# A change to a kernel

A Trainium2 kernel in raw Bass. Each change is traced through the code before it is run; then its result is given, and at the end why.

## The inputs

The reference program's inputs, by name, type and shape:

~~~text
x: float32 [16, 256, 1024]
ctx_2048: float32 [16, 256, 1024]
L0_attn_w_q: float32 [1024, 1024]
L0_attn_w_k: float32 [1024, 1024]
L0_attn_w_v: float32 [1024, 1024]
L0_attn_w_o: float32 [1024, 1024]
L0_ffn_A: float32 [8, 64, 1024]
L0_ffn_B: float32 [8, 1024, 64]
L0_ffn_Wr: float32 [8, 1024]
L0_ffn_br: float32 [8]
~~~

## The kernel

This version passes the check below. Parts that the changes do not touch are left out, as marked.

~~~python
from contextlib import ExitStack
import numpy as np
import concourse.bass as bass
from concourse import mybir
F32 = mybir.dt.float32
F16 = mybir.dt.float16
BF16 = mybir.dt.bfloat16
ALU = mybir.AluOpType
ACT = mybir.ActivationFunctionType
AX = mybir.AxisListType
P = 128
NB = 16
T = 256
NT = T // P
D = 1024
DT = D // P
H = 16
HD = D // H
NPAIR = H // 2
GROUP = 128
NG = D // GROUP
BANK = 512
NJ = 3
PVW = HD + 2
E = 8
R = 64
ER = E * R
ERT = ER // P
# ... lines 29 to 31 left out
E_SCALE = 64.0
LN_EPS = 1e-5
# ... lines 34 to 44 left out
IDENT_DONE = 4
# ... lines 46 to 52 left out
    rows = [slice(HD * e, HD * e + HD) for e in range(2)]
# ... lines 54 to 67 left out
def exponentials(act, prob, least):
    act.activation(prob[:, 0:P], prob[:, 0:P], ACT.Exp, scale=-1.0, bias=least[:, 0:1])
    return act.activation(prob[:, P:3 * P], prob[:, P:3 * P], ACT.Exp, scale=-1.0,
                          bias=least[:, 1:2])
def weights_times_values(pe, out, pT, v, h):
    for q, blocks in ((0, ((0, 0),)), (1, ((1, 0), (2, 1)))):
        for b, kt in blocks:
            for i, j in ((1, 0), (0, 1), (0, 0)):
                last = pe.matmul(out[:, q, 0:HD + 1], pT(i, b), v[:, j, kt, h, :],
# ... lines 77 to 79 left out
def program(nc, x, ctx, w_q, w_k, w_v, w_o, A, B, Wr, br, rope_cos, rope_sin, out):
    scratch = nc.dram_tensor("after_self_attention", (NB, T, D), F32, kind="Internal").ap()
    queries = nc.dram_tensor("queries", (NB, NT, P, 2 * D), F16, kind="Internal").ap()
    with ExitStack() as st:
        def sb(name, shape, dt=F32):
            return st.enter_context(nc.sbuf_tensor(name, shape, dt))
        ident = sb("ident", [P, P])
        mask = sb("mask", [P, 2 * P])
        ps_j = [st.enter_context(nc.psum_tensor(f"ps_j{k}", [P, BANK], F32)) for k in range(NJ)]
        ps_s = [st.enter_context(nc.psum_tensor(f"ps_s{k}", [P, BANK], F32)) for k in range(2)]
        ps_t = [st.enter_context(nc.psum_tensor(f"ps_t{k}", [P, BANK], F32)) for k in range(2)]
# ... lines 91 to 100 stand in the diff
    ident, mask = consts
    ps_j, ps_s, ps_t, ps_ob = banks
# ... lines 103 to 114 stand in the diff
    raw = sb("raw", [P, 2, 2, T])
    swp = sb("swp", [P, 2, T])
    qk = sb("qk", [P, 2, 2, T], F16)
    prob = sb("prob", [P, 2, 3 * P])
    halves = sb("halves", [P, 2, 2, 3 * P], F16)
# ... lines 120 to 125 left out
    nothing = sb("nothing", [P, 1])
    minus_half = sb("minus_half", [P, 1])
    NS = 4
    asum = sb("asum", [P, NS, NG])
    scaleW = sb("scaleW", [P, NS, NG])
    high = sb("high", [P, NS, NG], F16)
    low = sb("low", [P, NS, NG])
    thr = sb("thr", [P, NS, 2, NG])
    def staging(name, slots, pairs):
        with ExitStack() as tmp:
            return [tmp.enter_context(nc.sbuf_tensor(f"{n}_{name}", shape, dt)) for n, shape, dt in
# ... lines 137 to 145 left out
    x_t = x.rearrange("b (n p) d -> (b n) p d", p=P)
    scr_t = scratch.rearrange("b (n p) d -> (b n) p d", p=P)
    q_t = queries.rearrange("b n p d -> (b n) p d")
    GP = NB * NPAIR
# ... lines 150 to 176 left out
    def staged(n):
        if n < NQKV:
            stage, below, sign, rows = first_set
# ... lines 180 to 188 stand in the diff
    step_of = {c: g for g, c in extra.items()}
    NM = NT * NB
    x_load, q_load, q_store, stats_at, apply_at, split_at = {}, {}, {}, {}, {}, {}
    for m in range(2, NM):
        g, second = NPAIR * (m // 2 - 1), m % 2
        x_load[max(g + 3 if second else g - 2, -1)] = m
        stats_at[g + 4 if second else g - 1] = ("x", m)
        apply_at[g + 5 if second else g] = ("x", m)
        split_at[g + 5 if second else g + 2] = ("x", m)
    for m in range(NM):
# ... lines 199 to 205 stand in the diff
    split = {c: n for n, c in enumerate(splits)}
    def in_xin(c):
        return c[1] != 1 if c[0] == "x" else c[1] in (NM - 3, NM - 1)
    def tile(c):
# ... lines 210 to 216 stand in the diff
        return place[c] + 1
    with st:
        def sem(name):
            return st.enter_context(nc.semaphore(name))
        consts_done = sem("consts_done")
# ... lines 222 to 226 left out
        low_done = sem("low_done")
        compared = sem("compared")
        signs = sem("signs")
# ... lines 230 to 235 stand in the diff
        q2T_in = sem("q2T_in")
        res_in = [sem(f"res_in{k}") for k in range(2)]
        x1_out = [sem(f"x1_out{k}") for k in range(2)]
        q_out = sem("q_out")
        swapped = [sem(f"swapped{p}") for p in range(2)]
        j_ready = sem("j_ready")
# ... lines 242 to 266 left out
        zeroed = sem("zeroed")
        block = st.enter_context(nc.Block())
        def freed(c):
            if c[0] == "qk":
                return raw_done, c[1] + 1
            k = place[c] % NBANK
            return j_free[k], len([o for o in order[k:place[c] + 1:NBANK] if o[0] != "qk"])
# ... lines 274 to 284 left out
                return w_in[n % NS], 16 * (n // NS + 1)
            return wo_in[n % 2], 16 * ((n - NQKV) // 2 + 1)
        def weights_transposed(n):
# ... lines 288 to 295 stand in the diff
                    sp.wait_ge(signs, n - NS + 1)
                if n >= NQKV + 2:
                    sp.wait_ge(signs, n - 1)
                sp.dma_start(staged(n)[0], mats[m][t * P:t * P + P]) \
# ... lines 300 to 313 left out
            def load_x(m):
                sp.wait_ge(x_lo, split[before(("x", m))] + 1)
                sp.dma_start(xin[:], x_t[m]).then_inc(x_in, 16)
# ... lines 317 to 371 left out
            for to, source in ((cos, rope_cos), (sin, rope_sin)):
                sp.dma_start(to[:], source).then_inc(tables_in, 16)
# ... lines 374 to 381 left out
            for g in range(GEND):
# ... lines 383 to 388 left out
                if g % NPAIR == 2 and NPAIR < g < GEND - NPAIR:
                    transpose_y(g // NPAIR - 1)
                if g - 2 in split_at and split_at[g - 2][0] == "q":
                    store_queries(split_at[g - 2][1])
                if g in q_store:
# ... lines 394 to 399 stand in the diff
                    transpose_probabilities(g - SCORES)
                for n in tiles_at(g, 1) + tiles_at(g, 2):
# ... lines 402 to 408 stand in the diff
                if place[c] >= NBANK:
                    pe.wait_ge(*freed(order[place[c] - NBANK]))
                return bank(c)
            def queries_and_keys(g):
                b, s = g // NPAIR, g % NPAIR
                to = claim(("qk", g, 0))
# ... lines 415 to 421 left out
                split_product(pe, to[:, T:2 * T], lambda i, a: wkT[:, i, a, bass.ts(s, P)],
                              lambda i, a: xT[:, b % 2, i, a, :], DT).then_inc(j_ready, 1)
# ... lines 424 to 429 left out
            def weighted_sums(g):
# ... lines 431 to 437 left out
                for e in range(2):
                    last = weights_times_values(pe, ps_o[:, e],
                                                lambda i, k: probT[:, e, i, k], v, 2 * t + e)
                last.then_inc(o_ready, 1)
            def product_of_values(c):
                b, j = c[1], c[2]
                to = claim(c)
# ... lines 445 to 448 left out
                split_product(pe, to[:], lambda i, a: xT[:, b % 2, i, a, bass.ts(j // 2, P)],
                              lambda i, a: wvT[:, i, a, bass.ts(j % 2, BANK)], DT) \
                    .then_inc(j_ready, 1)
            def out_projection(c):
                b, j = c[1], c[2]
                to = claim(c)
                pe.wait_ge(yT_in, 32 * (b + 1))
                if b == 0 and j == 0:
                    pe.wait_ge(*weights_transposed(4 * DT - 1))
# ... lines 458 to 467 stand in the diff
                    weighted_sums(g - SUMS)
                if g in extra and extra[g][0] == "v":
# ... lines 470 to 473 left out
        def _(act):
            def scaled_rows(n):
                sign, rows = staged(n)[2:]
# ... lines 477 to 482 left out
                for i, scale in ((0, scaleW), (1, low)):
                    for g in range(NG):
                        cols = bass.ts(g, GROUP)
# ... lines 486 to 491 stand in the diff
                    act.wait_ge(*transposed(splits[split[c] - 1]))
                act.activation(xh[:, 0], tile(c), ACT.Copy).then_inc(x_hi, 1)
            def high_values(c):
                b, j = c[1], c[2]
                act.wait_ge(j_ready, ready(c))
                if b > 0:
                    act.wait_ge(o_ready, NPAIR * (b - 1) + 4 * (j % 2) + 4)
                act.activation(v[:, 0, j // 2, bass.ts(j % 2, H // 2), 0:HD],
                               bank(c)[:].rearrange("p (h d) -> p h d", d=HD),
                               ACT.Copy, scale=1.0 / W_SCALE).then_inc(v_hi, 1)
            def high_y(g):
# ... lines 503 to 506 left out
                act.activation(yh[:, :, 0, bass.ts(t, P)], y[:, g % 2], ACT.Copy).then_inc(y_hi, 1)
            def projection(g):
                act.wait_ge(j_ready, ready(("qk", g, 0)))
                if g > 1:
                    act.wait_ge(qk_done, g - 1)
                act.activation(raw[:, g % 2].rearrange("p w n -> p (w n)"), bank(("qk", g, 0))[:],
                               ACT.Copy, scale=1.0 / W_SCALE).then_inc(raw_done, 1)
# ... lines 514 to 526 left out
            for g in range(GEND):
# ... lines 528 to 531 left out
                if g < GP:
                    projection(g)
                for n in tiles_at(g, 0):
                    scaled_rows(n)
                if 0 <= g - SCORES < GP:
# ... lines 537 to 542 stand in the diff
                    scaled_rows(n)
        @block.gpsimd
        def _(pool):
            def reciprocal_root(c):
                pool.wait_ge(ln_stat, 4 * norm[c] + 4)
                pool.tensor_tensor(rstd[:], rstd[:], minus_half[:], ALU.pow).then_inc(ln_pow, 1)
            def low_tile(c):
                pool.wait_ge(x_hi, split[c] + 1)
                pool.tensor_tensor(xh[:, 1], tile(c), xh[:, 0], ALU.subtract).then_inc(x_lo, 1)
            def sines(g):
                pool.wait_ge(swapped[g % 2], 64 * (g // 2 + 1))
                pool.tensor_tensor(swp[:], swp[:],
                                   sin[:].unsqueeze(1).broadcast_to([P, 2, T]), ALU.mult) \
                    .then_inc(sin_done, 1)
            def low_y(g):
                pair = bass.ts(g % NPAIR, P)
                pool.wait_ge(y_hi, g + 1)
                pool.tensor_tensor(yh[:, :, 1, pair], y[:, g % 2], yh[:, :, 0, pair],
                                   ALU.subtract).then_inc(y_lo, 1)
            def low_probabilities(g):
                for e in range(2):
                    pool.wait_ge(prob_hi, 2 * g + e + 1)
                    pool.tensor_tensor(halves[:, e, 1, :], prob[:, e],
                                       halves[:, e, 0, :],
                                       ALU.subtract).then_inc(prob_lo, 1)
            make_identity(pool, ident, mask, consts_done)
            pool.memset(minus_half[:], -0.5).then_inc(zeroed, 1)
            pool.memset(v[:, 0, :, :, HD:HD + 1], 1.0).then_inc(zeroed, 1)
            pool.memset(v[:, 1, :, :, HD:HD + 1], 0.0).then_inc(zeroed, 1)
            pool.wait_ge(zeroed, 3)
            for c in norms[0:3]:
                reciprocal_root(c)
                if c in splits[0:2]:
                    low_tile(c)
            pool.wait_ge(tables_in, 32)
            for g in range(GEND):
                if 0 <= g - SCORES < GP:
                    sines(g - SCORES)
                if 0 <= g - SUMS - 1 < GP:
                    low_y(g - SUMS - 1)
                if g in stats_at:
                    reciprocal_root(stats_at[g])
                if 0 <= g - SCORES < GP:
                    low_probabilities(g - SCORES)
                if g in split_at:
                    low_tile(split_at[g])
        @block.vector
        def _(dve):
# ... lines 591 to 617 left out
            def tile_stats(c):
# ... lines 619 to 624 left out
                for j in range(2):
                    if c[0] == "q":
                        dve.wait_ge(*freed(("o", c[1] // 2, 2 * (c[1] % 2) + j)))
                    dve.bn_stats(stats[:, j, :], tile(c)[:, bass.ts(j, BANK)]).then_inc(ln_stat, 1)
                dve.wait_ge(ln_stat, 4 * n + 2)
                dve.memset(nothing[:], 0.0)
                dve.bn_aggr(mv[:], stats[:]).then_inc(ln_stat, 1)
                dve.wait_ge(ln_stat, 4 * n + 3)
                dve.tensor_scalar(rstd[:], mv[:, 1:2], LN_EPS, divisor * divisor, ALU.add,
                                  ALU.mult).then_inc(ln_stat, 1)
            def norm_apply(c):
# ... lines 636 to 638 left out
                dve.tensor_scalar(tile(c), tile(c), mv[:, 0:1], rstd[:],
                                  ALU.subtract, ALU.mult).then_inc(ln_done, 1)
            def low_values(c):
                b, j = c[1], c[2]
                heads = bass.ts(j % 2, H // 2)
                dve.wait_ge(v_hi, values.index(c) + 1)
                dve.scalar_tensor_tensor(
                    v[:, 1, j // 2, heads, 0:HD],
# ... lines 647 to 652 stand in the diff
                dve.wait_ge(j_ready, ready(c))
                dve.wait_ge(*sum_loaded(m))
                dve.scalar_tensor_tensor(z, bank(c)[:], 1.0 / W_SCALE, z, ALU.mult, ALU.add) \
                    .then_inc(freed(c)[0], 1)
# ... lines 657 to 663 left out
            def rotated(g):
# ... lines 665 to 670 left out
                dve.tensor_tensor(z, z, swp[:], ALU.add).then_inc(rot_done, 1)
# ... lines 672 to 696 left out
            dve.wait_ge(consts_done, IDENT_DONE)
            dve.wait_ge(tables_in, 32)
            for g in range(GEND):
# ... lines 700 to 707 left out
                if g in apply_at:
                    norm_apply(apply_at[g])
                if g in stats_at:
                    tile_stats(stats_at[g])
                for n in tiles_at(g, 1):
# ... lines 713 to 726 stand in the diff
    ps_l = ps_ob[:, 2 * NT * PVW:2 * NT * PVW + NT * E].rearrange("p (n e) -> p n e", n=NT)
    st = ExitStack()
    def sb(name, shape, dt=F32):
        return st.enter_context(nc.sbuf_tensor(name, shape, dt))
    def sem(name):
        return st.enter_context(nc.semaphore(name))
    x_t = scratch.rearrange("b (n p) d -> b p n d", p=P)
    q_t = queries.rearrange("b n p d -> b p n d")
    ctx_t = ctx.rearrange("b (n p) d -> b p n d", p=P)
    out_t = out.rearrange("b (n p) d -> b p n d", p=P)
    GP = NB * NPAIR
    SUMS = 3
    FIRST, SECOND = range(DT // 2), range(DT // 2, DT)
# ... lines 740 to 757 left out
            tuple(("x", k, 1) for k in range(4)) + (("e", 2, 2),),
            (("e", 3, 2), ("gate", 0, 1)))
# ... lines 760 to 782 stand in the diff
        hg = sb("hg", [P, NT, ER])
        hT = sb("hT", [P, 2, NT, ERT, P], F16)
        prob = sb("prob2", [P, 2, 2, 3 * P])
        halves = sb("halves2", [P, 2, 2, 2, 3 * P], F16)
        probT = sb("probT2", [P, 2, 2, 2, 3, P], F16)
# ... lines 788 to 792 left out
        nothing = sb("nothing2", [P, 1])
        minus_mean = sb("minus_mean", [P, NT])
        offset = sb("offset", [P, NT])
        minus_half = sb("minus_half2", [P, NT])
# ... lines 797 to 799 left out
        gexp = sb("gexp", [P, NT, E])
        rank = sb("rank", [P, NT, E])
        best = sb("best", [P, NT])
        total = sb("total", [P, NT])
        weight = sb("weight", [P, NT])
# ... lines 805 to 810 stand in the diff
        j_free = [sem(f"j_free2_{k}") for k in range(NBANK)]
        hi_done = sem("hi_done2")
# ... lines 813 to 832 left out
        zeroed = sem("zeroed2")
        block = st.enter_context(nc.Block())
        def bank(c):
            return ps_j[place[c] % NBANK]
        def ready(c):
            return place[c] + 1
        def freed(c):
            return j_free[place[c] % NBANK], place[c] // NBANK + 1
# ... lines 841 to 845 left out
        def _(sp):
            def transpose_probabilities(g):
                sp.wait_ge(prob_lo, 2 * g + 2)
                if g > 1:
                    sp.wait_ge(o_ready, g - 1)
                sp.dma_start_transpose(
                    probT[:, g % 2].rearrange("p e i k q -> p (e i k) q"),
                    halves[:, g % 2].rearrange("p e i n -> p (e i n)")) \
                    .then_inc(transposed(g)[0], 16)
            def store(f):
# ... lines 856 to 877 stand in the diff
            for k in range(3):
                sp.wait_ge(out_done[k], 16 * len(range(k, NB, 3)))
        @block.tensor
        def _(pe):
            def claim(c):
                if place[c] >= NBANK:
                    pe.wait_ge(*freed(order[place[c] - NBANK]))
                return bank(c)
            def transposes(src, c):
                to = claim(c)
                for a in range(2):
                    for n in range(NT):
                        last = pe.transpose(to[:, bass.ts(a * NT + n, P)],
                                            src[:, n, bass.ts(2 * c[2] + a, P)], ident[:])
                last.then_inc(j_ready, 1)
# ... lines 893 to 906 stand in the diff
                if t == 0:
                    pe.wait_ge(v_done, 2 * b + 2)
# ... lines 909 to 911 left out
                for e in range(2):
                    last = weights_times_values(pe, ps_o[:, e],
                                                lambda i, k: probT[:, g % 2, e, i, k],
                                                v[:, b % 2], 2 * t + e)
                last.then_inc(o_ready, 1)
            def logits(f):
                pe.wait_ge(*freed(("x", f, 3)))
                pe.wait_ge(y_done, min(NPAIR * (f + 2) - 1 - SUMS, GP))
                for n in range(NT):
                    last = split_product(pe, ps_l[:, n],
                                         lambda i, a: x3T[:, i, a, bass.ts(n, P)],
                                         lambda i, a: rT[:, i, a, :], DT)
                last.then_inc(l_ready, 1)
            def hidden(f, n, part):
                to = claim(("h", f, n)) if part is FIRST else bank(("h", f, n))
                last = split_product(pe, to[:], lambda i, a: x3T[:, i, a, bass.ts(n, P)],
                                     lambda i, a: aT[:, i, a, :], DT, part)
                if part is SECOND:
                    last.then_inc(j_ready, 1)
            def hidden_transposes(f, n):
                to = claim(("t", f, n))
                pe.wait_ge(*freed(("h", f, n)))
                for a in range(ERT):
                    last = pe.transpose(to[:, bass.ts(a, P)], hg[:, n, bass.ts(a, P)], ident[:])
                last.then_inc(j_ready, 1)
            def expert_out(f, j):
                n, half = j // 2, j % 2
                to = claim(("e", f, j))
                pe.wait_ge(*freed(("t", f, n)))
# ... lines 941 to 949 stand in the diff
                if g % NPAIR == NPAIR - 1 and 0 <= g // NPAIR - 1 < NB:
                    logits(g // NPAIR - 1)
                if 0 <= g - SUMS < GP:
# ... lines 953 to 967 left out
        def _(act):
            def high(dst, c):
                act.wait_ge(j_ready, ready(c))
                act.activation(dst, bank(c)[:], ACT.Copy).then_inc(hi_done, 1)
            def pair(k):
                return slice(2 * k, 2 * k + 2)
# ... lines 974 to 979 left out
            def values(b, n):
                if b > 0:
                    act.wait_ge(ctx_in, 16 * b)
                if b > 1:
                    act.wait_ge(o_ready, NPAIR * (b - 1))
                act.activation(v[:, b % 2, 0, n, :, 0:HD],
                               kv[:, n].rearrange("p (h d) -> p h d", d=HD),
                               ACT.Copy).then_inc(v_hi, 1)
            def norm_apply(f, a):
                act.wait_ge(ln_pow, 2 * f + 2)
                if f > 0:
                    act.wait_ge(j_ready, ready(("x", f - 1, 3)))
                act.activation(x3[:, a, :], x2[:, f % 3, a, :], ACT.Identity,
                               scale=rstd[:, a:a + 1], bias=offset[:, a:a + 1]) \
# ... lines 994 to 997 left out
            def probabilities(g):
                for e in range(2):
# ... lines 1000 to 1002 left out
                    act.wait_ge(exp_done, 2 * g + e + 1)
                    if g > 1:
# ... lines 1005 to 1014 stand in the diff
                    norm_apply(r - 1, 1)
                for c in listed(HIGH_AHEAD, g):
                    high(high_of(c), c)
                if g < GP:
# ... lines 1019 to 1024 stand in the diff
                    gate_exp(r - 1)
                if s == 4 and 0 <= r - 1 < NB:
                    norm_apply(r - 1, 0)
                if s == 7 and r + 1 < NB:
                    values(r + 1, 0)
        @block.gpsimd
        def _(pool):
# ... lines 1032 to 1038 left out
            def values(b, n):
                pool.wait_ge(v_hi, 2 * b + n + 1)
                pool.tensor_tensor(v[:, b % 2, 1, n, :, 0:HD],
                                   kv[:, n].rearrange("p (h d) -> p h d", d=HD),
                                   v[:, b % 2, 0, n, :, 0:HD], ALU.subtract) \
# ... lines 1044 to 1051 stand in the diff
                                   x1[:, b % 2, :, pair], ALU.add).then_inc(x2_done, 1)
            def low_probabilities(g):
                for e in range(2):
                    pool.wait_ge(prob_hi, 2 * g + e + 1)
                    pool.tensor_tensor(halves[:, g % 2, e, 1, :], prob[:, g % 2, e],
                                       halves[:, g % 2, e, 0, :],
                                       ALU.subtract).then_inc(prob_lo, 1)
            pool.memset(minus_half[:], -0.5).then_inc(zeroed, 1)
# ... lines 1060 to 1076 stand in the diff
                    values(r, 1)
        @block.vector
        def _(dve):
# ... lines 1080 to 1083 left out
            def norm_sums(n):
# ... lines 1085 to 1088 left out
                for a in range(NT):
                    dve.bn_aggr(mv[:, a, :], stats_x2[:, a]).then_inc(ln_stat, 1)
# ... lines 1091 to 1099 left out
            def low_pair(to, c):
                a = slice(2 * c[2], 2 * c[2] + 2)
                low(to[:, 1, a, :], to[:, 0, a, :], c)
# ... lines 1103 to 1139 left out
            def gated(f, n):
# ... lines 1141 to 1144 left out
                dve.tensor_tensor(hg[:, n].rearrange("p (e r) -> p e r", e=E),
                                  bank(c)[:].rearrange("p (e r) -> p e r", e=E),
                                  gate[:, n].unsqueeze(2).broadcast_to([P, E, R]),
                                  ALU.mult).then_inc(freed(c)[0], 1)
# ... lines 1149 to 1155 left out
            def normalised(g):
                b, t = g // NPAIR, g % NPAIR
                dve.wait_ge(o_ready, g + 1)
                dve.reciprocal(rinv[:], ps_o[:, :, :, HD]).then_inc(recip_done, 1)
                if t == 0 and b > 2:
                    dve.wait_ge(out_done[b % 3], 16 * (b // 3))
                dve.wait_ge(recip_done, g + 1)
                dve.tensor_tensor(
                    x2[:, b % 3, :, bass.ts(t, P)].rearrange("p n (e d) -> p e n d", e=2),
# ... lines 1165 to 1176 stand in the diff
                    normalised(g - SUMS)
                for kind, b, k in listed(LAST, g):
                    if kind == "k":
                        low_pair(kT[:, b % 2], ("k", b, k))
                    elif kind == "x":
# ... lines 1182 to 1186 left out
                    elif kind == "e":
                        add_expert_out(b, k)
                    else:
# ... lines 1190 to 1195 stand in the diff
                if s == 3 and 0 <= r - 1 < NB:
# ... lines 1197 to 1279 stand in the diff
                                                  / np.float32(half))).astype(np.float32)
    angle = np.outer(freq, np.arange(T, dtype=np.float32)).astype(np.float64)
    cos = np.tile(np.cos(angle), (4, 1))
# ... lines 1283 to 1299 left out
~~~

## The check

Each version is built for the chip and then run in the instruction-level simulator with its race detector on. The run must end, and the outputs must be finite and agree with the reference within bounds. A version can fail by a data race, a semaphore race, a deadlock, NaN or inf, wrong values, a read of memory that it has not written, or a refusal by the build. The simulator fills memory that was never written with NaN and refuses most reads of bytes that still belong to an earlier tile.

## Change 1, to the kernel above

~~~diff
--- before.py
+++ after.py
@@ -91,10 +91,19 @@
         ps_o = st.enter_context(nc.psum_tensor("ps_o", [P, BANK], F32))
         banks = (ps_j, ps_s, ps_t, ps_o)
         consts = (ident, mask)
+        with ExitStack() as tmp:
+            begun = second_half_inputs(nc, tmp, "ahead")
         self_attention(nc, consts, banks, (w_q, w_k, w_v, w_o), rope_cos, rope_sin, x, scratch,
-                       queries)
-        second_half(nc, consts, banks, A, B, Wr, br, scratch, queries, ctx, out)
-def self_attention(nc, consts, banks, mats, rope_cos, rope_sin, x, scratch, queries):
+                       queries, A, B, Wr, br, ctx, begun)
+        second_half(nc, consts, banks, scratch, queries, ctx, begun, out)
+def second_half_inputs(nc, st, name):
+    def sb(what, shape, dt=F32):
+        return st.enter_context(nc.sbuf_tensor(f"{what}_{name}", shape, dt))
+    return (sb("aT", [P, 2, DT, ER], F16), sb("bT", [P, 2, ERT, D], F16), sb("kv", [P, NT, D]),
+            sb("rT", [P, 2, DT, E], F16), sb("bias", [P, E]), sb("rank_of", [P, E]),
+            sb("kT", [P, 2, 2, DT, T], F16), sb("qT0", [P, NT, 2 * D], F16))
+def self_attention(nc, consts, banks, mats, rope_cos, rope_sin, x, scratch, queries, A, B, Wr, br,
+                   ctx, begun):
     st = ExitStack()
     def sb(name, shape, dt=F32):
         return st.enter_context(nc.sbuf_tensor(name, shape, dt))
@@ -103,12 +112,18 @@
     ps_j = ps_j + ps_t
     ps_o = ps_ob[:, 0:2 * NT * PVW].rearrange("p (e n d) -> p e n d", e=2, n=NT)
     NBANK = len(ps_j)
+    with ExitStack() as tmp:
+        second_half_inputs(nc, tmp, "place")
+        a_in = tmp.enter_context(nc.sbuf_tensor("a_in", [P, ERT, D], F32))
+        b_in = tmp.enter_context(nc.sbuf_tensor("b_in", [P, DT, ER], F32))
+        r_in = tmp.enter_context(nc.sbuf_tensor("r_in", [E, D], F32))
+    aT, bT, kv, rT, bias, rank_of, kT, qT0 = begun
     wqT, wkT, wvT = [sb(f"wT{m}", [P, 2, DT, D], F16) for m in range(3)]
+    xT = sb("xT", [P, 2, 2, DT, T], F16)
     xin = sb("xin", [P, D])
     cos = sb("cos", [P, T])
     sin = sb("sin", [P, T])
     xh = sb("xh", [P, 2, D], F16)
-    xT = sb("xT", [P, 2, 2, DT, T], F16)
     y = sb("y", [P, 2, NT, P])
     yh = sb("yh", [P, NT, 2, D], F16)
     v = sb("v", [P, 2, NT, H, HD + 1], F16)
@@ -180,9 +195,14 @@
             return stage[:, n % NS], below[:], sign[:, n % 2], rows[:, n % 2]
         stage, below, sign, rows = last_set
         return stage[:, n % 2], below[:], sign[:, 0], rows[:, 0]
+    NX = 2 * ERT + DT + 1
+    experts = {GP: list(range(3)), GP + 1: list(range(3, 10)), GP + 2: list(range(10, NX + 4))}
+    def experts_at(g):
+        return [("w", 0, c) for c in experts.get(g, [])]
     order = []
     for g in range(GEND):
         order += [("qk", g, 0)] if g < GP else []
+        order += experts_at(g)
         order += [extra[g]] if g in extra else []
     place = {c: n for n, c in enumerate(order)}
     values = [c for c in order if c[0] == "v"]
@@ -199,7 +219,8 @@
         g = step_of["o", m // 2, 2 * (m % 2) + 1]
         q_load[g - 2 if m >= NM - 3 else g - 1] = m
         q_store[g + 1] = m
-        stats_at[g + 1], apply_at[g + 2], split_at[g + 2] = ("q", m), ("q", m), ("q", m)
+        if m < NM - NT:
+            stats_at[g + 1], apply_at[g + 2], split_at[g + 2] = ("q", m), ("q", m), ("q", m)
     norms = [("x", 0), ("x", 1)] + [stats_at[g] for g in sorted(stats_at)]
     splits = [("x", 0), ("x", 1)] + [split_at[g] for g in sorted(split_at)]
     norm = {c: n for n, c in enumerate(norms)}
@@ -210,7 +231,7 @@
         return xin[:] if in_xin(c) else xres[:].rearrange("p k i -> p (k i)")
     def before(c):
         users = [o for o in splits if in_xin(o) == in_xin(c)]
-        return users[users.index(c) - 1]
+        return users[users.index(c) - 1 if c in users else -1]
     def bank(c):
         return ps_j[place[c] % NBANK]
     def ready(c):
@@ -230,6 +251,12 @@
         halved = sem("halved")
         wT_in = [sem(f"wT_in{p}") for p in range(2)]
         woT_in = sem("woT_in")
+        a_loaded = [sem(f"a_loaded{k}") for k in range(ERT)]
+        b_loaded = sem("b_loaded")
+        r_loaded = sem("r_loaded")
+        kv_in = sem("kv_in")
+        begun_in = sem("begun_in")
+        ahead_hi = sem("ahead_hi")
         x_first = [sem(f"x_first{k}") for k in range(2)]
         x_in = sem("x_in")
         xT_in = [sem(f"xT_in{k}") for k in range(2)]
@@ -288,8 +315,38 @@
             if n < NQKV:
                 return wT_in[n % 2], 16 * (n // 2 + 1)
             return woT_in, 16 * (n - NQKV + 1)
+        def halves_of(c):
+            if c < 2 * ERT:
+                k, j = c // 2, c % 2
+                return [aT[:, i, 4 * j:4 * j + 4, bass.ts(k, P)] for i in range(2)]
+            if c < 2 * ERT + DT:
+                return [bT[:, i, :, bass.ts(c - 2 * ERT, P)] for i in range(2)]
+            if c < NX:
+                return [rT[:, i] for i in range(2)]
+            return [kT[:, 0, i, 2 * (c - NX):2 * (c - NX) + 2, :] for i in range(2)]
+        def bank_of(c):
+            to = halves_of(c)[0]
+            n = to.shape[1] * to.shape[2]
+            return bank(("w", 0, c))[:, 0:n].rearrange("p (a n) -> p a n", a=to.shape[1])
+        def factor(c):
+            return E_SCALE if c < NX else 1.0
         @block.sync
         def _(sp):
+            def load_experts():
+                sp.wait_ge(j_ready, ready(("v", NB - 1, 3)))
+                rows = A.rearrange("e r d -> (e r) d")
+                for k in range(ERT):
+                    sp.dma_start(a_in[:, k], rows[k * P:k * P + P]).then_inc(a_loaded[k], 16)
+                for k in range(DT):
+                    sp.dma_start(b_in[:, k].rearrange("p (e r) -> p e r", e=E),
+                                 B[:, k * P:k * P + P, :].rearrange("e p r -> p e r")) \
+                        .then_inc(b_loaded, 16)
+                sp.dma_start(r_in[:], Wr).then_inc(r_loaded, 16)
+            def load_first():
+                sp.wait_ge(j_ready, ready(("qk", GP - 1, 0)))
+                sp.dma_start(kv[:], ctx[0].rearrange("(n p) d -> p n d", p=P)).then_inc(kv_in, 16)
+                sp.dma_start(qT0[:], queries[0].rearrange("n p d -> p n d")).then_inc(begun_in, 16)
+                sp.dma_start(bias[:], br.partition_broadcast(P)).then_inc(begun_in, 16)
             def load_weights(n):
                 m, t = tiles[n]
                 if NS <= n < NQKV:
@@ -394,6 +451,10 @@
                     store_sum(q_store[g])
                 if g < GP:
                     swap(g)
+                if g == GP - 4:
+                    load_experts()
+                if g == GP:
+                    load_first()
                 for n in tiles_at(g, 0):
                     transpose_weights(n)
                 if 0 <= g - SCORES < GP:
@@ -402,7 +463,8 @@
                     transpose_weights(n)
             for k in range(2):
                 sp.wait_ge(x1_out[k], 16 * NB)
-            sp.wait_ge(q_out, 16 * NM)
+            sp.wait_ge(q_out, 16 * (NM - NT))
+            sp.wait_ge(begun_in, 32)
         @block.tensor
         def _(pe):
             def claim(c):
@@ -458,10 +520,42 @@
                 split_product(pe, to[:], lambda i, a: yT[:, i, a, bass.ts(j // 2, P)],
                               lambda i, a: woT[:, i, a, bass.ts(j % 2, BANK)], DT) \
                     .then_inc(j_ready, 1)
+            def expert_transposes(c):
+                to = claim(("w", 0, c))
+                if c < 2 * ERT:
+                    k, j = c // 2, c % 2
+                    if j == 0:
+                        pe.wait_ge(a_loaded[k], 16)
+                    for a in range(4):
+                        last = pe.transpose(to[:, bass.ts(a, P)],
+                                            a_in[:, k, bass.ts(4 * j + a, P)], ident[:])
+                elif c < 2 * ERT + DT:
+                    if c == 2 * ERT:
+                        pe.wait_ge(b_loaded, 16 * DT)
+                    for a in range(ERT):
+                        last = pe.transpose(to[:, bass.ts(a, P)],
+                                            b_in[:, c - 2 * ERT, bass.ts(a, P)], ident[:])
+                elif c < NX:
+                    pe.wait_ge(r_loaded, 16)
+                    for a in range(DT):
+                        last = pe.transpose(to[:, bass.ts(a, E)],
+                                            r_in[:, bass.ts(a, P)], ident[0:E, 0:E])
+                else:
+                    if c == NX:
+                        pe.wait_ge(kv_in, 16)
+                    for a in range(2):
+                        for n in range(NT):
+                            last = pe.transpose(to[:, bass.ts(a * NT + n, P)],
+                                                kv[:, n, bass.ts(2 * (c - NX) + a, P)], ident[:])
+                last.then_inc(j_ready, 1)
             pe.wait_ge(zeroed, 3)
             for g in range(GEND):
                 if g < GP:
                     queries_and_keys(g)
+                if g == GP:
+                    pe.wait_ge(consts_done, IDENT_DONE)
+                for c in experts.get(g, []):
+                    expert_transposes(c)
                 if 0 <= g - SCORES < GP:
                     scores(g - SCORES)
                 if 0 <= g - SUMS < GP:
@@ -486,6 +580,10 @@
                         last = act.activation(rows[:, i, cols], sign[:, cols], ACT.Copy,
                                               scale=scale[:, n % NS, g:g + 1])
                     last.then_inc(halved, 1)
+            def high_ahead(c):
+                act.wait_ge(j_ready, ready(("w", 0, c)))
+                act.activation(halves_of(c)[0], bank_of(c), ACT.Copy, scale=factor(c)) \
+                    .then_inc(ahead_hi, 1)
             def high_tile(c):
                 act.wait_ge(ln_done, norm[c] + 1)
                 if split[c] > 0:
@@ -537,6 +635,8 @@
                     probabilities(g - SCORES)
                 for n in tiles_at(g, 1):
                     scaled_rows(n)
+                for c in experts.get(g, []):
+                    high_ahead(c)
                 if g in split_at:
                     high_tile(split_at[g])
                 for n in tiles_at(g, 2):
@@ -647,6 +747,11 @@
                     bank(c)[:].rearrange("p (h d) -> p h d", d=HD),
                     1.0 / W_SCALE, v[:, 0, j // 2, heads, 0:HD],
                     ALU.mult, ALU.subtract).then_inc(freed(c)[0], 1)
+            def low_ahead(c):
+                dve.wait_ge(ahead_hi, c + 1)
+                dve.scalar_tensor_tensor(halves_of(c)[1], bank_of(c), factor(c), halves_of(c)[0],
+                                         ALU.mult, ALU.subtract) \
+                    .then_inc(freed(("w", 0, c))[0], 1)
             def add_projection(c):
                 m = 2 * c[1] + c[2] // 2
                 z = tile(("q", m))[:, bass.ts(c[2] % 2, BANK)]
@@ -713,14 +818,17 @@
                     ternary(n)
                 if 0 <= g - SCORES < GP:
                     maxima(g - SCORES)
+                for c in experts.get(g, []) if g < GP + 2 else []:
+                    low_ahead(c)
                 if 0 <= g - SUMS < GP:
                     normalised(g - SUMS)
+                for c in experts.get(g, []) if g == GP + 2 else []:
+                    low_ahead(c)
                 for n in tiles_at(g, 2):
                     ternary(n)
-def second_half(nc, consts, banks, A, B, Wr, br, scratch, queries, ctx, out):
+def second_half(nc, consts, banks, scratch, queries, ctx, begun, out):
     ident, mask = consts
     ps_j, ps_s, ps_t, ps_ob = banks
-    ps_e = ps_j
     ps_j = ps_j + ps_t
     NBANK = len(ps_j)
     ps_o = ps_ob[:, 0:2 * NT * PVW].rearrange("p (e n d) -> p e n d", e=2, n=NT)
@@ -760,23 +868,21 @@
     def listed(table, g):
         return [(c[0], g // NPAIR - c[2], c[1]) + c[3:] for c in table[g % NPAIR]
                 if 0 <= g // NPAIR - c[2] < NB]
-    order = [("k", 0, k) for k in range(4)]
+    order = []
     for g in range(GEND):
         order += [c[0:3] for c in listed(EXTRA, g) if c[3] is not SECOND]
     place = {c: n for n, c in enumerate(order)}
     with st:
-        aT = sb("aT", [P, 2, DT, ER], F16)
-        bT = sb("bT", [P, 2, ERT, D], F16)
-        rT = sb("rT", [P, 2, DT, E], F16)
-        bias = sb("bias", [P, E])
-        rank_of = sb("rank_of", [P, E])
-        kv = sb("kv", [P, NT, D])
+        second_half_inputs(nc, st, "kept")
+        aT, bT, kv, rT, bias, rank_of, kT, qT0 = begun
+        qT = [qT0, sb("qT1", [P, NT, 2 * D], F16)]
         v = sb("v2", [P, 2, 2, NT, H, HD + 1], F16)
-        kT = sb("kT", [P, 2, 2, DT, T], F16)
-        qT = sb("qT", [P, 2, NT, 2 * D], F16)
         x1 = sb("x1", [P, 2, NT, D])
-        expert_weights(nc, ident, ps_e, aT, bT, rT, bias, rank_of, A, B, Wr, br,
-                       ((kv[:], ctx_t[0]), (qT[:, 0], q_t[0]), (x1[:, 0], x_t[0])))
+        q_last = sb("q_last", [P, NT, D])
+        qh_last = sb("qh_last", [P, NT, 2, D], F16)
+        q_stats = sb("q_stats", [P, NT, 2, 6])
+        q_mv = sb("q_mv", [P, NT, 2])
+        q_rstd = sb("q_rstd", [P, NT])
         x2 = sb("x2", [P, 3, NT, D])
         x3 = sb("x3", [P, NT, D])
         x3T = sb("x3T", [P, 2, DT, T], F16)
@@ -805,6 +911,12 @@
         onehot = sb("onehot", [P, NT, E])
         gate = sb("gate", [P, NT, E])
         ctx_in, x1_in = sem("ctx_in"), sem("x1_in")
+        q_last_in = sem("q_last_in")
+        q_stat = sem("q_stat")
+        q_pow = sem("q_pow")
+        q_norm = sem("q_norm")
+        q_hi = sem("q_hi")
+        q_lo = sem("q_lo")
         qT_in = [sem(f"qT_in{k}") for k in range(2)]
         out_done = [sem(f"out_done{k}") for k in range(3)]
         j_ready = sem("j_ready2")
@@ -856,22 +968,31 @@
                 for j in range(4):
                     sp.wait_ge(*freed(("e", f, j)))
                 sp.dma_start(out_t[f], x2[:, f % 3]).then_inc(out_done[f % 3], 16)
+            def transpose_last_queries(n):
+                sp.wait_ge(q_lo, n + 1)
+                sp.dma_start_transpose(qT[(NB - 1) % 2][:, n].rearrange("p (a q) -> p a q", q=P),
+                                       qh_last[:, n].rearrange("p i d -> p (i d)")) \
+                    .then_inc(q_last_in, 16)
+            sp.dma_start(x1[:, 0], x_t[0]).then_inc(x1_in, 16)
             for g in range(GP):
                 b, s = g // NPAIR, g % NPAIR
                 if s == 1 and b + 1 < NB:
-                    sp.wait_ge(j_ready, ready(("k", b, 3)))
+                    if b > 0:
+                        sp.wait_ge(j_ready, ready(("k", b, 3)))
                     sp.wait_ge(v_done, 2 * b + 2)
                     sp.dma_start(kv[:], ctx_t[b + 1]).then_inc(ctx_in, 16)
                 if s == 0 and b >= 3:
                     store(b - 3)
-                if s == 2 and b + 1 < NB:
+                if s == 2 and b + 2 < NB:
                     if b > 0:
                         sp.wait_ge(s_ready, H * b)
-                    sp.dma_start(qT[:, (b + 1) % 2], q_t[b + 1]).then_inc(qT_in[(b + 1) % 2], 16)
+                    sp.dma_start(qT[(b + 1) % 2][:], q_t[b + 1]).then_inc(qT_in[(b + 1) % 2], 16)
                 if s == 4 and b + 1 < NB:
                     if b > 0:
                         sp.wait_ge(x2_done, NPAIR * b)
                     sp.dma_start(x1[:, (b + 1) % 2], x_t[b + 1]).then_inc(x1_in, 16)
+                if b == NB - 2 and s >= NPAIR - NT:
+                    transpose_last_queries(s - (NPAIR - NT))
                 transpose_probabilities(g)
             for f in range(NB - 3, NB):
                 store(f)
@@ -893,14 +1014,16 @@
             def scores(g):
                 b, t = g // NPAIR, g % NPAIR
                 slot = b % 2
-                if t == 0:
+                if t == 0 and b > 0:
                     pe.wait_ge(*freed(("k", b, 3)))
-                    if b > 0:
+                    if b < NB - 1:
                         pe.wait_ge(qT_in[slot], 16 * ((b + 1) // 2))
+                    else:
+                        pe.wait_ge(q_last_in, 16 * NT)
                 if g > 0:
                     pe.wait_ge(max_done, 4 * g)
                 causal_scores(pe, ps_s,
-                              lambda i, r, n: qT[r, slot, n, bass.ts(DT * i + t, P)],
+                              lambda i, r, n: qT[slot][r, n, bass.ts(DT * i + t, P)],
                               lambda i, r: kT[r, slot, i, t], s_ready)
             def weighted_sums(g):
                 b, t = g // NPAIR, g % NPAIR
@@ -941,9 +1064,7 @@
                 split_product(pe, to[:], lambda i, a: hT[:, i, n, a, :],
                               lambda i, a: bT[:, i, a, bass.ts(half, BANK)], ERT) \
                     .then_inc(j_ready, 1)
-            pe.wait_ge(zeroed, 5)
-            for k in range(4):
-                transposes(kv, ("k", 0, k))
+            pe.wait_ge(zeroed, 5 + E)
             for g in range(GEND):
                 if g < GP:
                     scores(g)
@@ -1005,10 +1126,9 @@
                         act.wait_ge(*transposed(g - 2))
                     act.activation(halves[:, g % 2, e, 0, :], prob[:, g % 2, e], ACT.Copy) \
                         .then_inc(prob_hi, 1)
-            for k in range(4):
-                high(kT[:, 0, 0, pair(k), :], ("k", 0, k))
-            for n in range(NT):
-                values(0, n)
+            def high_last_queries(n):
+                act.wait_ge(q_norm, n + 1)
+                act.activation(qh_last[:, n, 0], q_last[:, n], ACT.Copy).then_inc(q_hi, 1)
             for g in range(GEND):
                 r, s = g // NPAIR, g % NPAIR
                 if s == 5 and 0 <= r - 1 < NB:
@@ -1019,6 +1139,10 @@
                     probabilities(g)
                 for c in listed(HIGH_BEHIND, g):
                     high(high_of(c), c)
+                if g < NT:
+                    values(0, g)
+                if r == NB - 2 and s >= NPAIR - NT:
+                    high_last_queries(s - (NPAIR - NT))
                 if s == 0 and 1 <= r < NB:
                     values(r, 1)
                 if s == 7 and 0 <= r - 1 < NB:
@@ -1044,8 +1168,8 @@
                     .then_inc(v_done, 1)
             def residual(g):
                 b, t = g // NPAIR, g % NPAIR
-                if t == 0 and b > 0:
-                    pool.wait_ge(x1_in, 16 * b)
+                if t == 0:
+                    pool.wait_ge(x1_in, 16 * (b + 1))
                 pool.wait_ge(y_done, g + 1)
                 pair = bass.ts(t, P)
                 pool.tensor_tensor(x2[:, b % 3, :, pair], x2[:, b % 3, :, pair],
@@ -1060,17 +1184,31 @@
             for b in range(2):
                 pool.memset(v[:, b, 0, :, :, HD:HD + 1], 1.0).then_inc(zeroed, 1)
                 pool.memset(v[:, b, 1, :, :, HD:HD + 1], 0.0).then_inc(zeroed, 1)
-            pool.wait_ge(zeroed, 5)
-            for n in range(NT):
-                values(0, n)
+            for e in range(E):
+                pool.memset(rank_of[:, e:e + 1], float(E - e)).then_inc(zeroed, 1)
+            pool.wait_ge(zeroed, 5 + E)
+            def last_root():
+                pool.wait_ge(q_stat, 3 * NT + 1)
+                pool.tensor_tensor(q_rstd[:], q_rstd[:], minus_half[:], ALU.pow) \
+                    .then_inc(q_pow, 1)
+            def low_last_queries(n):
+                pool.wait_ge(q_hi, n + 1)
+                pool.tensor_tensor(qh_last[:, n, 1], q_last[:, n], qh_last[:, n, 0],
+                                   ALU.subtract).then_inc(q_lo, 1)
             for g in range(GEND):
                 r, s = g // NPAIR, g % NPAIR
                 if s == 4 and 0 <= r - 1 < NB:
                     reciprocal_root(r - 1)
+                if r == NB - 2 and s == NPAIR - NT:
+                    last_root()
                 if 0 <= g - SUMS < GP:
                     residual(g - SUMS)
                 if g < GP:
                     low_probabilities(g)
+                if g < NT:
+                    values(0, g)
+                if r == NB - 2 and s >= NPAIR - NT:
+                    low_last_queries(s - (NPAIR - NT))
                 if s == 7 and r + 1 < NB:
                     values(r + 1, 0)
                 if s == 0 and 1 <= r < NB:
@@ -1165,12 +1303,30 @@
                     ps_o[:, :, :, 0:HD],
                     rinv[:].unsqueeze(3).broadcast_to([P, 2, NT, HD]),
                     ALU.mult).then_inc(y_done, 1)
-            for k in range(4):
-                low_pair(kT[:, 0], ("k", 0, k))
+            def last_stats():
+                dve.wait_ge(x1_in, 16 * NB)
+                for n in range(NT):
+                    for j in range(2):
+                        dve.bn_stats(q_stats[:, n, j, :],
+                                     x1[:, (NB - 1) % 2, n, bass.ts(j, BANK)]).then_inc(q_stat, 1)
+                dve.wait_ge(q_stat, 2 * NT)
+                dve.memset(nothing[:], 0.0)
+                for n in range(NT):
+                    dve.bn_aggr(q_mv[:, n, :], q_stats[:, n]).then_inc(q_stat, 1)
+                dve.wait_ge(q_stat, 3 * NT)
+                dve.tensor_scalar(q_rstd[:], q_mv[:, :, 1], LN_EPS, float(HD), ALU.add,
+                                  ALU.mult).then_inc(q_stat, 1)
+            def last_queries(n):
+                dve.wait_ge(q_pow, 1)
+                dve.tensor_scalar(q_last[:, n], x1[:, (NB - 1) % 2, n], q_mv[:, n, 0:1],
+                                  q_rstd[:, n:n + 1], ALU.subtract, ALU.mult).then_inc(q_norm, 1)
+            dve.wait_ge(zeroed, 5 + E)
             for g in range(GEND):
                 r, s = g // NPAIR, g % NPAIR
                 if g < GP:
                     maxima(g)
+                if r == NB - 2 and s >= NPAIR - NT:
+                    last_queries(s - (NPAIR - NT))
                 if s == 7 and 0 <= r - 1 < NB:
                     biased_logits(r - 1)
                 if 0 <= g - SUMS < GP:
@@ -1190,6 +1346,8 @@
                         if k == 0:
                             gate_second(b)
                         gated(b, k)
+                if r == NB - 2 and s == NPAIR - NT - 1:
+                    last_stats()
                 if s == 7 and r < NB:
                     dve.wait_ge(x2_done, NPAIR * r + NPAIR // 2)
                     half_stats(r, 0)
@@ -1197,83 +1355,6 @@
                     dve.wait_ge(x2_done, NPAIR * r)
                     half_stats(r - 1, 1)
                     norm_sums(r - 1)
-def expert_weights(nc, ident, ps, aT, bT, rT, bias, rank_of, A, B, Wr, br, early):
-    with ExitStack() as st:
-        a_in = st.enter_context(nc.sbuf_tensor("a_in", [P, ERT, D], F32))
-        b_in = st.enter_context(nc.sbuf_tensor("b_in", [P, DT, ER], F32))
-        r_in = st.enter_context(nc.sbuf_tensor("r_in", [E, D], F32))
-        loaded = [st.enter_context(nc.semaphore(f"{n}_in_sem")) for n in ("b", "r", "bias")]
-        a_loaded = [st.enter_context(nc.semaphore(f"a_loaded{k}")) for k in range(ERT)]
-        early_in = st.enter_context(nc.semaphore("early_in2"))
-        moved = st.enter_context(nc.semaphore("moved"))
-        hi_kept = st.enter_context(nc.semaphore("hi_kept"))
-        lo_kept = st.enter_context(nc.semaphore("lo_kept"))
-        block = st.enter_context(nc.Block())
-        def place(c):
-            if c < 2 * ERT:
-                k, j = c // 2, c % 2
-                return [aT[:, i, 4 * j:4 * j + 4, bass.ts(k, P)] for i in range(2)]
-            if c < 2 * ERT + DT:
-                return [bT[:, i, :, bass.ts(c - 2 * ERT, P)] for i in range(2)]
-            return [rT[:, i] for i in range(2)]
-        def product(c):
-            n = DT * E if c == 2 * ERT + DT else BANK
-            return ps[c % NJ][:, 0:n].rearrange("p (a n) -> p a n", a=DT if n < BANK else 4)
-        @block.sync
-        def _(sp):
-            rows = A.rearrange("e r d -> (e r) d")
-            for k in range(ERT):
-                sp.dma_start(a_in[:, k], rows[k * P:k * P + P]).then_inc(a_loaded[k], 16)
-            for k in range(DT):
-                sp.dma_start(b_in[:, k].rearrange("p (e r) -> p e r", e=E),
-                             B[:, k * P:k * P + P, :].rearrange("e p r -> p e r")) \
-                    .then_inc(loaded[0], 16)
-            sp.dma_start(r_in[:], Wr).then_inc(loaded[1], 16)
-            sp.dma_start(bias[:], br.partition_broadcast(P)).then_inc(loaded[2], 16)
-            for to, source in early:
-                sp.dma_start(to, source).then_inc(early_in, 16)
-            sp.wait_ge(loaded[2], 16)
-            sp.wait_ge(early_in, 16 * len(early))
-        @block.gpsimd
-        def _(pool):
-            for e in range(E):
-                pool.memset(rank_of[:, e:e + 1], float(E - e))
-        @block.tensor
-        def _(pe):
-            for c in range(2 * ERT + DT + 1):
-                if c >= NJ:
-                    pe.wait_ge(lo_kept, c - NJ + 1)
-                if c < 2 * ERT:
-                    k, j = c // 2, c % 2
-                    if j == 0:
-                        pe.wait_ge(a_loaded[k], 16)
-                    for a in range(4):
-                        last = pe.transpose(ps[c % NJ][:, bass.ts(a, P)],
-                                            a_in[:, k, bass.ts(4 * j + a, P)], ident[:])
-                elif c < 2 * ERT + DT:
-                    if c == 2 * ERT:
-                        pe.wait_ge(loaded[0], 16 * DT)
-                    for a in range(ERT):
-                        last = pe.transpose(ps[c % NJ][:, bass.ts(a, P)],
-                                            b_in[:, c - 2 * ERT, bass.ts(a, P)], ident[:])
-                else:
-                    pe.wait_ge(loaded[1], 16)
-                    for a in range(DT):
-                        last = pe.transpose(ps[c % NJ][:, bass.ts(a, E)],
-                                            r_in[:, bass.ts(a, P)], ident[0:E, 0:E])
-                last.then_inc(moved, 1)
-        @block.scalar
-        def _(act):
-            for c in range(2 * ERT + DT + 1):
-                act.wait_ge(moved, c + 1)
-                act.activation(place(c)[0], product(c), ACT.Copy, scale=E_SCALE) \
-                    .then_inc(hi_kept, 1)
-        @block.vector
-        def _(dve):
-            for c in range(2 * ERT + DT + 1):
-                dve.wait_ge(hi_kept, c + 1)
-                dve.scalar_tensor_tensor(place(c)[1], product(c), E_SCALE, place(c)[0],
-                                         ALU.mult, ALU.subtract).then_inc(lo_kept, 1)
 def rope_tables():
     half = HD // 2
     freq = (np.float32(1) / np.float32(10000) ** (np.arange(half, dtype=np.float32)
~~~

### Trace

1. The hunks, in order.
- Top level: `second_half_inputs` makes `begun` handles inside a closed stack. Both halves get new arguments.
- `self_attention`: placeholders named `place`, then `a_in`, `b_in`, `r_in`, all released. `xT` moves to right after `wvT`.
- Order: 21 items `("w",0,c)` at steps GP, GP+1 and GP+2. Stats, apply and split of q tiles 30 and 31 are dropped. `before` changes.
- Semaphores `a_loaded`, `b_loaded`, `r_loaded`, `kv_in`, `begun_in`, `ahead_hi`. SP gains `load_experts` and `load_first`. The `q_out` end wait drops.
- PE `expert_transposes`, ACT `high_ahead`, DVE `low_ahead`, over `ps_j` banks.
- Second half: `expert_weights` and the first k items go; `qT` splits into two tensors; queries of batch 15 are made from `x1`; `x1_in` counts shift; values(0,n) move into the loop; `rank_of` memsets move.

2. Addresses, per partition from the common base: `aT` 0–16384, `bT` –32768, `kv` –40960, `rT`, `bias`, `rank_of` –41280, `kT` –57664, `qT0` –65856, `a_in` –82240, `b_in` –98624, `r_in` –102720. The live tensors are `wqT` 0–32768, `wkT` –65536, `wvT` –98304, `xT` –114688. `b_in` and `r_in` therefore reach only `xT` slot 0 (98304–106496). The `kept` call is the first allocation inside the second half, after `ident` and `mask`, so the handles name the same bytes.

3. Could `load_experts` overwrite something live? It waits for `j_ready` at `ready(("v", NB-1, 3))`. The Trainium skill's TensorE page states that matmuls start and complete in program order, so every `wvT` read is over. Slot 0 of `xT` served batch 14, whose products come earlier; batch 15 uses slot 1. Closed.

4. `load_first` waits for product `("qk",127,0)`. That ends all `wkT` reads, and the 320 bytes of `qT0` inside `wvT` are also past their last read. `aT` and `bT` are written by ACT after `ready(("w",0,c))`, which lies after qk 127. Closed. `qT0` reads `queries[0]` from DRAM. The `q_out` waits that order this are in the left-out SP lines. Transposed rows must pass through an SBUF buffer, whose reuse needs such a wait, but the line is not printed.

5. Banks: `NBANK` is 5. NX = 8+8+1 = 17, so the items are 0–2, 3–9 and 10–20. Could the PE wait on a bank that DVE frees only after a later PE instruction? PE issues the experts before `scores` and `weighted_sums` in a step; DVE issues `maxima(g-SCORES)` before `low_ahead`, and at GP+2 also `normalised(g-SUMS)`. Item 8 needs item 3 freed at GP+1, and item 15 needs item 10 freed at GP+2. This closes if SCORES is 1 and SUMS is 2, and fails if either is one larger. Both constants are left out.

6. What the printed code says of them: SP does `transpose_y` at step 8b+2, before `swap(8b+2)`. `low_y(8b-1)` runs at Pool step 8b+SUMS, after `sines(8b+SUMS-SCORES)`. With SUMS 3 and SCORES 1, a transpose needing all eight pairs would wait on its own later swap, so that pair is unlikely. SUMS 2 puts `low_y` at exactly 8b+2. Three items at GP, where `maxima(127)` still runs, and seven at GP+1 also fit SCORES 1. The value pair (2, 3) is not excluded. Under (1, 2), step GP+1 does `low_ahead` before `normalised(127)`, while PE runs items 3–9 before `weighted_sums(127)`; neither waits backwards. At GP+2 no `normalised` is left.

7. `freed` counts the non-qk items per bank, and `low_ahead` increments that same semaphore after `ahead_hi >= c+1`. ACT and DVE accesses to a bank are ordered. `halves_of` shapes: 4×128 for A and B, 8×8 for R, 2×256 for k; the bank views are 512 or 64 columns. The transposes are fp32 with `ident` cut to 8×8 for `r_in`. The DVE operands are one PSUM input and one SBUF input. `kv_in` 16, `b_loaded` 128 and each `a_loaded` 16 are full counts. Closed.

8. `before`: q30 is in `xres`, not in splits, and takes the last user, q28. q31 in `xin` takes q29. These are the previous answers. `store_sum` still runs for every m, so `x1_out` reaches 16·NB. Query stores number 30, matching `16 * (NM - NT)`.

9. Second half, start. `kT[:,0]`, `kv` and `qT0` are complete: PE waited for `kv_in`, SP for `begun_in` 32, and the block ended. ACT and Pool do values(0,0) and values(0,1) at g = 0, 1. PE needs `v_done` 2 at g = 3. SP at g = 1 waits for `v_done` 2 before refilling `kv`; Pool reaches it through `low_probabilities(1)`, and no transpose is awaited before pair 2. No cycle. `zeroed`: 1+4+8 = 13 = 5+E, and DVE waits before reading `rank_of`.

10. `x1_in`: could the first load and the b = 1 load fill one count together? SP issues the second at g = 4, after `transpose_probabilities(3)` waited for `prob_lo` 8. Pool raises that after `residual(0)`, which waited for `x1_in` 16. Ordered. The last load gives 256, which `last_stats` expects.

11. `qT_in`: slot 1 gets b = 1,3..13, slot 0 gets b = 2..14. At b = 2, 16·(3//2) = 16; at b = 14, 112; at b = 13, 112. Batch 15 waits for `q_last_in` 32 from two transposes. Overwriting slot 1 at g = 118: SP has already waited for `prob_lo` of pair 117, so batch 13's scores are over.

12. Last queries. `q_stat`: 4 `bn_stats`, 2 `bn_aggr`, 1 `tensor_scalar` = 7 = 3·NT+1; the waits at 4 and 6 match. DVE computes stats at 117, Pool takes the root at 118 before `residual(115)`, and DVE `last_queries(0)` at 118 precedes `normalised(115)`. ACT then rounds, Pool subtracts, and SP transposes before pair 118's transpose. ACT `probabilities(118)` needs only transpose 116, and `probabilities(119)` needs 117. No cycle. The `(i d)` blocks give index `8i+t`, as `scores` reads. All transposes are issued from SP, so there is one stream. `float(HD)` stands for `divisor*divisor`; the value is left out, though 64 is the usual square.

13. Space, second half: printed buffers total 192696 bytes, including the new 16.5 KB and `ident`/`mask`. About 20 KB of the usable 208 KiB remains for the left-out tensors. Where `("k",0,k)` was used, the printed reads are guarded by `b > 0`. The `hi_done` index in `low` is left out.

14. Weighing: no printed fault is found. The riskiest new access is the DMA into `b_in` and `r_in` over `wvT` and `xT` slot 0, closed by `sp.wait_ge(j_ready, ready(("v", NB - 1, 3)))`. The main residue is a PE/DVE bank cycle in steps GP+1 and GP+2, which depends on SCORES and SUMS; the printed order favours values under which it does not close. The forecast is a pass.

Verdict before the run: it passes the check (chance of passing: 74 in 100).

### Result

The version passed the check. It also gave the right result on a Trainium2 chip.

## Why change 1 passed

A near version read memory that it had not written, or went out of bounds:

~~~text
RuntimeError: Attempt to read data for sbuf tensor qT0_now (id: 67) accessed memory that's potentially conflicting with
  - qT0_ahead (line 99, 
~~~

From that version to this one:

~~~diff
--- before.py
+++ after.py
@@ -92,7 +92,9 @@
         banks = (ps_j, ps_s, ps_t, ps_o)
         consts = (ident, mask)
+        with ExitStack() as tmp:
+            begun = second_half_inputs(nc, tmp, "ahead")
         self_attention(nc, consts, banks, (w_q, w_k, w_v, w_o), rope_cos, rope_sin, x, scratch,
-                       queries, A, B, Wr, br, ctx)
-        second_half(nc, consts, banks, scratch, queries, ctx, out)
+                       queries, A, B, Wr, br, ctx, begun)
+        second_half(nc, consts, banks, scratch, queries, ctx, begun, out)
 def second_half_inputs(nc, st, name):
     def sb(what, shape, dt=F32):
@@ -102,5 +104,5 @@
             sb("kT", [P, 2, 2, DT, T], F16), sb("qT0", [P, NT, 2 * D], F16))
 def self_attention(nc, consts, banks, mats, rope_cos, rope_sin, x, scratch, queries, A, B, Wr, br,
-                   ctx):
+                   ctx, begun):
     st = ExitStack()
     def sb(name, shape, dt=F32):
@@ -112,8 +114,9 @@
     NBANK = len(ps_j)
     with ExitStack() as tmp:
-        aT, bT, kv, rT, bias, rank_of, kT, qT0 = second_half_inputs(nc, tmp, "ahead")
+        second_half_inputs(nc, tmp, "place")
         a_in = tmp.enter_context(nc.sbuf_tensor("a_in", [P, ERT, D], F32))
         b_in = tmp.enter_context(nc.sbuf_tensor("b_in", [P, DT, ER], F32))
         r_in = tmp.enter_context(nc.sbuf_tensor("r_in", [E, D], F32))
+    aT, bT, kv, rT, bias, rank_of, kT, qT0 = begun
     wqT, wkT, wvT = [sb(f"wT{m}", [P, 2, DT, D], F16) for m in range(3)]
     xT = sb("xT", [P, 2, 2, DT, T], F16)
@@ -824,5 +827,5 @@
                 for n in tiles_at(g, 2):
                     ternary(n)
-def second_half(nc, consts, banks, scratch, queries, ctx, out):
+def second_half(nc, consts, banks, scratch, queries, ctx, begun, out):
     ident, mask = consts
     ps_j, ps_s, ps_t, ps_ob = banks
@@ -871,5 +874,6 @@
     place = {c: n for n, c in enumerate(order)}
     with st:
-        aT, bT, kv, rT, bias, rank_of, kT, qT0 = second_half_inputs(nc, st, "now")
+        second_half_inputs(nc, st, "kept")
+        aT, bT, kv, rT, bias, rank_of, kT, qT0 = begun
         qT = [qT0, sb("qT1", [P, NT, 2 * D], F16)]
         v = sb("v2", [P, 2, 2, NT, H, HD + 1], F16)
@@ -988,7 +992,7 @@
                         sp.wait_ge(x2_done, NPAIR * b)
                     sp.dma_start(x1[:, (b + 1) % 2], x_t[b + 1]).then_inc(x1_in, 16)
-                transpose_probabilities(g)
                 if b == NB - 2 and s >= NPAIR - NT:
                     transpose_last_queries(s - (NPAIR - NT))
+                transpose_probabilities(g)
             for f in range(NB - 3, NB):
                 store(f)
~~~

The easiest place to break is the hand-over of the prefetched tensors. `load_first` and the ACT and DVE lines fill `qT0`, `kT`, `kv`, `aT` and `bT` during `self_attention`, and the second half reads them. Equal addresses are not enough. The check refuses most reads of bytes that still belong to another tensor, so here the writer and the reader must use one handle.

`begun = second_half_inputs(nc, tmp, "ahead")` makes the handles once. Both functions take them through `aT, bT, kv, rT, bias, rank_of, kT, qT0 = begun`. The calls named `"place"` and `"kept"` only reserve the same bytes, and their results are dropped.

In the near version, `second_half` took its handles from `second_half_inputs(nc, st, "now")`, while `self_attention` wrote through its own `"ahead"` set. The message names exactly that: a read of `qT0_now` conflicts with `qT0_ahead`. The reading instruction is not named; the first `scores` is likely.

The rule comes from the check's statement and the message. The bytes themselves were loaded, so harm on a chip from the name alone is unlikely; the near version on a chip is not run.

The bytes stay sound because `self_attention` overlays them only behind waits such as `sp.wait_ge(j_ready, ready(("qk", GP - 1, 0)))`.

The trace in hindsight. The forecast was right. Step 2 came nearest to the deciding point, with "the handles name the same bytes", but it closed on addresses and never asked under which name the bytes were written and read. Step 14 named the `b_in` and `r_in` loads as riskiest; their wait is sound, yet it is not what the near version broke.

Step 13 is false in "printed buffers total 192696 bytes": the printed small tensors add 308, giving 193004; about 20 KB still remains.

The pass settles the bank-cycle doubt of steps 5 and 6: neither larger lag can hold. It also settles the space doubt of step 13. Steps 4, 5, 6, 12 and 13 rested on left-out lines or a guess, among them the `q_out` waits, `SCORES`, `SUMS` and `divisor`.

To carry over. When a change fills SBUF in one phase for a later phase that allocates the same bytes again, check that the writes and the reads go through the same tensor handle, as well as that the addresses agree and the old contents are past their last read.
